# A change to a kernel

A Trainium2 kernel in raw Bass. Each change is traced through the code before it is run; then its result is given, and at the end why.

## The inputs

From the reference program:

~~~python
kernel_name = 'mk_conv_preact_d4_conv_nchw16_r2_52a106'
~~~

The reference program's inputs, by name, type and shape:

~~~text
x: float32 [8, 16, 64, 64]
L0_conv_W: float32 [4, 4, 48, 48, 3, 3]
L0_conv_b: float32 [4, 4, 48]
L1_conv_weight: float32 [16, 16, 3, 3]
L2_conv_base_weight: float32 [16, 16, 9, 9]
L2_conv_spline_weight: float32 [16, 16, 9, 9, 8]
L2_conv_spline_scaler: float32 [16, 16, 9, 9]
L2_conv_bias_weight: float32 [16]
L3_conv_combinator: float32 [16, 144]
L3_conv_bias: float32 [16]
~~~

## The kernel

This version passes the check below. Parts that the changes do not touch are left out, as marked.

~~~python
from contextlib import ExitStack
import numpy as np
import concourse.bass as bass
from concourse import mybir
P = 128
C = 16
WD = 64
HT = 64
PIX = 512
B = 8
K3 = 3
NG = 3
KC = K3 * C
TAPS = 9
TRIPLE = 3
# ... lines 16 to 21 stand in the diff
CB_COLUMNS = 48
# ... lines 23 to 25 left out
PAIRS = 5
RQ = 16
RX = 32
RW = RX + 1
TS = RQ * RW
EVEN = (RQ + 1) * RW
PATCH = EVEN + TS
HOFF = EVEN
SEG = 1 + EVEN + TS
LEAD = 1 + TS
HALF = B // 2
PIECE = 2 * SEG
SLOTS_K = 4
# ... lines 39 to 44 left out
TOP = 1 + EVEN
# ... lines 46 to 54 left out
        self.rows = 6 * C if self.m == 3 else P
# ... lines 56 to 59 left out
    cells = []
# ... lines 61 to 89 left out
        first = 576 if kind == "33" else 0
# ... lines 91 to 123 left out
CLEARS = [(0, 1536), (1536, 3072), (3072, 4416), (4416, 5760), (5760, W2_SIZE)]
L3_AT = W2_SIZE
def build(nc, x, l0w, l0b, l1w, l2base, l2spline, l2scale, l2bias, l3w, l3bias, consts, out):
    F32, F32R = mybir.dt.float32, mybir.dt.float32r
    ALU, ACT = mybir.AluOpType, mybir.ActivationFunctionType
    cells = lattice()
# ... lines 130 to 132 left out
    for cell in cells:
# ... lines 134 to 137 left out
    LAT = nc.dram_tensor("lattice", (n_rows, 2 * SEG), F32, kind="Internal").ap()
    LATS = LAT.rearrange("x (s f) -> (x s) f", s=2)
    TP = {}
    for cell in cells:
# ... lines 142 to 150 left out
    for cell in cells:
# ... lines 152 to 158 left out
        cell = cells[s // B]
# ... lines 160 to 166 left out
    def chunks_to(i):
        s = piece_step(i)
        return chunks_before[s] + cells[s // B].chunks * (i - pieces_before[s] + 1) // cells[s // B].pieces
    TURN_STEPS = {(k, 2): f"cell{k + 2}" for k in range(9)}
    TURN_STEPS.update({(9, 0): "cell11", (9, 3): "cell12", (10, 2): "cell13", (11, 2): "cell14", (12, 2): "cell15"})
# ... lines 172 to 177 stand in the diff
    for name in TURNS:
        if name == "kan":
            total += 16 * 4
        elif name.startswith("cell"):
            total += 16 * 8 * len(TP[int(name[4:])])
        tp_after[name] = total
# ... lines 184 to 188 left out
    EVENT_AT = {event: n + 2 for n, event in enumerate(EVENTS)}
    ctx = ExitStack()
    with ctx:
        def sb(name, shape, dt=F32):
            return ctx.enter_context(nc.sbuf_tensor(name, shape, dt))
        def sem(name):
            return ctx.enter_context(nc.semaphore(name))
        X = sb("X", [P, B, PIX])
        S = sb("S", [P, SLOTS_K * PIECE + SLOTS_S * SSLOT])
        F = sb("F", [P, SLOTS_F * 2 * PIECE], F32R)
        WA = sb("WA", [P, WA_SIZE], F32R)
        WX = sb("WX", [P, 8 * P + 1600], F32R)
        W3 = sb("W3", [P, 2, 4, P], F32R)
        KS = sb("KS", [P, 1782])
        RAW = [sb(f"RAW{i}", [NG * C, NG * C * 9]) for i in range(2)]
        RAW_ONE = [sb(f"RAW_ONE{i}", [C, C * 9]) for i in range(2)]
        KAN = sb("KAN", [P, FEATS * K3, KC])
        OT = sb("OT", [4 * C, 2, RQ, WD])
        G = sb("G", [P, P])
        CB = sb("CB", [P, CB_COLUMNS])
        IDF = sb("IDF", [NG * C, NG * C])
        BN_IN = sb("BN_IN", [NG * C, C])
        BN_REP = sb("BN_REP", [NG * C, YI, C])
        BIAS = sb("BIAS", [P, NC])
        OB_IN = sb("OB_IN", [2, C])
        OB_REP = sb("OB_REP", [2, YI, C])
        OB = sb("OB", [P, 2])
        STATS = sb("STATS", [P, B, 6])
        MV = sb("MV", [P, B, 2])
# ... lines 218 to 221 left out
        OWN = CB[:, BASES + 5 + YI:BASES + 5 + 2 * YI]
# ... lines 223 to 225 left out
        RS = sb("RS", [P, B])
        NBI = sb("NBI", [P, B])
        EDGE = sb("EDGE", [P, 4, BASES])
        EDGE_HI = sb("EDGE_HI", [P, BASES], F32R)
        EDGE_ROW = sb("EDGE_ROW", [P, PAIRS - 1, 2])
        W1 = WX[:, 0:8 * P].rearrange("p (a t m) -> p a t m", a=2, m=P)
# ... lines 232 to 239 stand in the diff
        KAN_FLAT = KAN[:, :, :].rearrange("p q k -> p (q k)")
        NS1 = [KAN_FLAT[:, r * TS:(r + 1) * TS] for r in range(2)]
        NS = [KS[:, r * TS:(r + 1) * TS] for r in range(2)]
        SILU = KS[:, 2 * TS:3 * TS]
# ... lines 244 to 254 left out
        def wide(a):
            return a.rearrange("p (y w) -> p y w", w=RW)
        def pixels(a):
            return a.rearrange("p (y w) -> p y w", w=RX)
# ... lines 259 to 270 left out
        LAST_BANK = PB[3:5]
# ... lines 272 to 281 stand in the diff
        kan_ready = sem("kan_ready")
        pool_step = sem("pool_step")
        pool_const = sem("pool_const")
# ... lines 285 to 291 stand in the diff
        wa_clear = sem("wa_clear")
        ns_clear = sem("ns_clear")
# ... lines 294 to 300 stand in the diff
        w1_loaded, w2_loaded, w3_loaded = sem("w1_loaded"), sem("w2_loaded"), sem("w3_loaded")
        mv_ready = sem("mv_ready")
        group_ready = sem("group_ready")
# ... lines 304 to 310 stand in the diff
        raw_read = sem("raw_read")
# ... lines 312 to 328 left out
        edge_ready, edge_step, edge_done = sem("edge_ready"), sem("edge_step"), sem("edge_done")
# ... lines 330 to 335 left out
        def dma_total(dmas):
            return 16 * len(list(dmas))
        def raw_slot(s):
            first = halves_before[s] % SLOTS_K * PIECE
            return flat[:, first:first + cells[s // B].halves * PIECE]
        def raw_view(s, h):
            cell, raw = cells[s // B], raw_slot(s)
            if cell.kind == "33":
                return raw.rearrange("p (t f) -> p t f", t=4)[:, :, h * HOFF:h * HOFF + LEAD]
            return raw[0:cell.in_rows, 0:COLUMNS[cell.kind]]
        def piece_view(s, h, part):
            cell, slot = cells[s // B], (pieces_before[s] + h) % SLOTS_F
# ... lines 348 to 357 stand in the diff
            return target_row(p, b, o, r)
        def row_loads(rows, k, g, b):
            even, odd = (source_row(k, g, b, r) for r in range(2))
            if odd == even + C:
# ... lines 362 to 366 left out
            even, odd = (LAT[first:first + C].rearrange("c (s f) -> c s f", s=2) for first in (even, odd))
# ... lines 368 to 371 left out
        def patch_loads(even_rows, odd_rows, k, g, b):
            even, odd = (LATS[2 * first:2 * first + HALO] for first in (source_row(k, g, b, r) for r in range(2)))
# ... lines 374 to 376 left out
        def input_loads(s):
            k, b = divmod(s, B)
            cell, raw = cells[k], raw_slot(s)
            for g in range(cell.n_in):
# ... lines 381 to 383 left out
                else:
                    even, odd = (raw[(r * n + g % 2) * HALO:(r * n + g % 2 + 1) * HALO, t * PATCH:(t + 1) * PATCH]
                                 for r in range(2))
                    yield from patch_loads(even, odd, k, g, b)
        def output_stores(s):
            k, b = divmod(s, B)
            cell, st = cells[k], staged(s)
            if cell.m == 3:
                first = target_row(k, b, 0, 0)
                yield LAT[first:first + 3 * HALO], st[0:3 * HALO, 1:1 + 2 * SEG]
            elif cell.m == 2:
                first = target_row(k, b, 0, 0)
                for s2 in range(2):
                    yield (LAT[first:first + 4 * C, s2 * SEG:(s2 + 1) * SEG],
# ... lines 398 to 403 stand in the diff
            for s in range(2):
                for h in range(2):
                    rows = s * 4 * C + h * HALO
                    if h == 0:
                        yield dst[:, s * SEG:s * SEG + EVEN + s], st[rows:rows + HALO, 1 - s:TOP]
                    else:
                        yield dst[:, s * SEG + EVEN + s:(s + 1) * SEG], st[rows:rows + HALO, 1:2 + TS - s]
# ... lines 411 to 425 left out
        def taps_view(name, part):
            rows, size, skip, n, step, first, run = taps_shape(name)
# ... lines 428 to 460 left out
        def cell_spread(cell):
            def to(rows, at, n, t=None):
                dst = WA[rows, W_AT[cell.k] + at:W_AT[cell.k] + at + n].bitcast(F32)
                return dst if t is None else dst.rearrange("p (t f) -> p t f", t=t)
            low, high, every = slice(0, 4 * C), slice(4 * C, P), slice(0, P)
            taps = TP[cell.k][0]
            if cell.m == 3:
                if cell.n_in == 3:
                    for part in range(2):
                        for g, rows in enumerate((low, high)):
                            yield to(rows, part * 288, 288), taps[part, :, g]
                at, g = (576, 2) if cell.n_in == 3 else (0, 0)
                for rows in (low, high):
                    yield to(rows, at, 288), taps[0, :, g]
                yield to(low, at + 288, 192), taps[1, :, g, :, 96:288]
                yield to(high, at + 288, 96), taps[1, :, g, :, 0:96]
            elif cell.kind == "22":
                for part in range(2):
                    src = taps[part].rearrange("r g c s (t f) -> (r g c s) t f", t=4)
                    for dy in range(2):
                        yield to(every, (part * 2 + dy) * 2 * P, 2 * P, 4), src[:, :, dy * 2 * HALO:(dy + 1) * 2 * HALO]
            elif cell.kind == "12":
                hi, lo = (taps[part].rearrange("r g c s (t f) -> (r g c s) t f", t=4) for part in range(2))
                for dy in range(2):
                    cols = slice(dy * 2 * HALO, (dy + 1) * 2 * HALO)
                    for rows in (low, high):
                        yield to(rows, dy * 2 * P, 2 * P, 4), hi[:, :, cols]
                    yield to(low, (4 + dy) * P, P, 2), lo[:, 0:2, cols]
                    yield to(high, (4 + dy) * P, P, 2), lo[:, 2:4, cols]
            else:
                for part in range(2):
                    src = taps[part].rearrange("r g c s (u f) -> (r g c s) u f", u=4)
                    for dy in range(3):
                        yield to(every, (part * 3 + dy) * 2 * P, 2 * P, 4), src[:, :, dy * HALO:dy * HALO + 4 * C]
                if cell.n_in == 3:
                    hi, lo = (TP[cell.k][1][part].rearrange("r g c s (u f) -> (r g c s) u f", u=4) for part in range(2))
                    for dy in range(3):
                        cols = slice(dy * HALO, dy * HALO + 4 * C)
                        for rows in (low, high):
                            yield to(rows, (12 + dy * 2) * P, 2 * P, 4), hi[:, :, cols]
                        yield to(low, (18 + dy) * P, P, 2), lo[:, 0:2, cols]
                        yield to(high, (18 + dy) * P, P, 2), lo[:, 2:4, cols]
# ... lines 503 to 518 left out
        def kan_spread(what):
            def blocks(first, n):
                return W2[:, first:first + n * 4 * 4 * C].bitcast(F32).rearrange("p (u f) -> p u f", f=4 * C)
            for part in range(2):
                for s in range(2):
                    src = TPK[part, s].rearrange("p (u f) -> p u f", f=C)
                    if what == part:
                        for y in range(4):
                            first, last = max(y - 1, 0), min(y + 1, 3)
# ... lines 528 to 531 left out
                    if what == 2:
                        for odd in range(2):
                            n = PAIRS - odd
                            for side in range(2):
                                row, y = odd * 4 * C + side * HALO + s * C, 3 * side
                                yield (blocks(halo_weights(part, 0, 0), n)[row:row + C, :, y * C:(y + 1) * C],
                                       src[2 * side * C:(2 * side + 1) * C, odd * 4 * PAIRS:(odd * PAIRS + n) * 4])
        def share(n, b, parts):
            b = min(max(b, 0), parts)
            return n * b // parts
        w_after = {}
        for par in range(2):
            n = 0
            for cell in cells[par::2]:
                n += dma_total(cell_spread(cell))
                w_after[cell.k] = n
        W2_DMAS = sum(dma_total(kan_spread(what)) for what in range(3))
        def started(b):
# ... lines 550 to 576 left out
        def out_dmas(b):
            for y in range(4):
# ... lines 579 to 589 stand in the diff
            sp.dma_start(RAW_ONE[0][:, :], l1w.rearrange("o i k d -> o (i k d)")).then_inc(single_loaded, 16)
# ... lines 591 to 596 stand in the diff
                for dst, src in image_halos(F1[:, z, :, 0:TS], F1[:, z, :, TS:2 * TS], True):
                    sp.dma_start(dst, src).then_inc(l1_halo[z], 16)
            def store_outputs(s):
                if s // B < NC - 1:
                    sp.wait_ge(evac_done, chunks_before[s + 1])
                    for dst, src in output_stores(s):
                        sp.dma_start(dst, src).then_inc(image_stored[s % B], 16)
            for s in range(STEPS):
                k, b = divmod(s, B)
                q, before = halves_before[s] % SLOTS_K, last_user[s]
                if before is not None and COPIES[cells[before // B].kind]:
                    sp.wait_ge(raw_read, copied_before[before + 1])
                elif before is not None:
                    sp.wait_ge(lo_ready, pieces_before[before + 1])
# ... lines 611 to 617 stand in the diff
                    sp.dma_start(dst, src).then_inc(image_loaded[q], 16)
                if s >= STORE_LAG:
                    store_outputs(s - STORE_LAG)
                if (k, b) in RAW_STEPS:
                    sp.wait_ge(turned, TURN_AT[f"cell{RAW_STEPS[k, b] - 2}"])
# ... lines 623 to 647 left out
            sp.wait_ge(l3_clear, 2)
            l3_halos(B - 2)
            l3_halos(B - 1)
            for b in range(B - 3, B):
                sp.wait_ge(out_staged, b + 1)
                for dst, src in list(out_dmas(b))[0:2]:
                    sp.dma_start(dst, src).then_inc(stored[b % 2], 16)
            for b in range(B - 2, B):
# ... lines 656 to 669 stand in the diff
                pool.wait_ge(pool_norm, n)
                pool.tensor_tensor(NBI[:, images], GM[:, par, 0], RS[:, images], ALU.mult).then_inc(norm_ready, 1)
# ... lines 672 to 687 left out
            def spread_cell(k, b, parts):
                if b == 0:
                    pool.wait_ge(tp_stored, tp_after[f"cell{k}"])
                dmas = list(cell_spread(cells[k]))
                for dst, src in dmas[share(len(dmas), b, parts):share(len(dmas), b + 1, parts)]:
                    pool.dma_start(dst, src).then_inc(w_loaded[k % 2], 16)
# ... lines 694 to 748 left out
            def clear_w2(n):
                first, last = CLEARS[n]
                pool.memset(W2[:, first:last].bitcast(F32), 0.0).then_inc(w2_clear, 1)
            def spread_kan(what, b, parts):
                if b == 0:
                    pool.wait_ge(tp_stored, tp_after["kan"])
                    pool.wait_ge(w2_clear, (3, 4, 5)[what])
                dmas = list(kan_spread(what))
# ... lines 757 to 770 stand in the diff
                    pool.wait_ge(out_done, chunks_before[s])
# ... lines 772 to 779 stand in the diff
                if k == 5 and b == 3:
# ... lines 781 to 789 left out
                    kan_mask(range(4, 8))
# ... lines 791 to 796 stand in the diff
                    spread_cell(13, b, 8)
                for name, at in (("circular", 5 * B + 6), ("conv", 9 * B + 7)):
                    if at <= s < at + 3:
                        spread_single(name, s - at)
# ... lines 801 to 869 left out
            for b in range(B - 2, B):
# ... lines 871 to 884 stand in the diff
                act.wait_ge(turned, n)
                act.activation(taps_view(name, 0), turned_view(name), ACT.Copy).then_inc(turned_hi, 1)
            def normalise(dst, src, b, rows=slice(0, P)):
                return act.activation(dst, src, ACT.Identity, bias=NBI[rows, b:b + 1], scale=RS[rows, b:b + 1])
# ... lines 889 to 900 left out
            def evacuate(s, chunks):
# ... lines 902 to 904 left out
                for c in chunks:
                    n = chunks_before[s] + c
                    at = 1 + (c // 2 * HOFF + c % 2 * (SEG + 1) if cell.m == 3 else c * HOFF)
# ... lines 908 to 910 left out
            def l1_rows(j):
# ... lines 912 to 922 left out
                if j >= SLOTS_1:
# ... lines 924 to 946 stand in the diff
                if s >= SLOTS_S and (s - SLOTS_S) // B < NC - 1:
# ... lines 948 to 952 left out
                for h in range(cell.pieces):
                    ahead = pieces_before[s] + h + 2
                    if ahead < TOTP:
                        split_hi(piece_step(ahead), ahead - pieces_before[piece_step(ahead)])
# ... lines 957 to 962 stand in the diff
            def kan_image(b):
                act.wait_ge(norm_ready, EVENT_AT[1, b])
# ... lines 965 to 1040 left out
        @block.vector
# ... lines 1042 to 1094 stand in the diff
                nc.vector.tensor_tensor(NV[:, cols], m, m, ALU.mult).then_inc(dve_step, 1)
                dve.wait_ge(dve_step, next(steps))
                nc.vector.scalar_tensor_tensor(VE[:, cols], NV[:, cols], -1.0, v, ALU.mult, ALU.subtract)\
                    .then_inc(nv_ready, 1)
            def image_stats(blk, b):
                par = EVENT_AT[blk, b] % B
                nc.vector.bn_stats(STATS[:, par], X[:, b]).then_inc(dve_step, 1)
                dve.wait_ge(dve_step, next(steps))
                nc.vector.bn_aggr(MV[:, par], STATS[:, par]).then_inc(dve_step, 1)
                dve.wait_ge(dve_step, next(steps))
                squares(slice(par, par + 1))
            def tail(blk, b):
                n = EVENT_AT[blk, b]
# ... lines 1108 to 1115 stand in the diff
            for g in range(NG):
                rows = slice(32 * g, 32 * (g + 1))
# ... lines 1118 to 1120 left out
            last.then_inc(dve_step, 1)
            dve.wait_ge(dve_step, next(steps))
            for r in (0, 3):
                nc.vector.scalar_tensor_tensor(bias[:, 0:3, r], bank[:, 0:3, r, RIGHT], SIDE[:, 0:1], bias[:, 0:3, r],
                                               ALU.mult, ALU.add)
# ... lines 1126 to 1156 stand in the diff
                slot = i % SLOTS_F
# ... lines 1158 to 1160 left out
                if own is None:
                    last = nc.vector.tensor_tensor(lo, raw, hi, ALU.subtract)
                elif cell.kind == "33":
                    nc.vector.tensor_tensor(lo[:, 0:2], raw[:, 0:2], hi[:, 0:2], ALU.subtract)
                    last = nc.vector.tensor_tensor(lo[0:4 * C, 2:4], raw[0:4 * C, 2:4], hi[0:4 * C, 2:4],
                                                   ALU.subtract)
                else:
                    nc.vector.tensor_tensor(lo[:, 0:own], raw[:, 0:own], hi[:, 0:own], ALU.subtract)
                    last = nc.vector.tensor_tensor(lo[0:4 * C, own:], raw[0:4 * C, own:], hi[0:4 * C, own:],
# ... lines 1170 to 1188 left out
            for s in range(STEPS):
                k, b = divmod(s, B)
                for ahead in range(pieces_before[s] + 2, min(pieces_before[s + 1] + 2, TOTP)):
# ... lines 1192 to 1198 stand in the diff
                    dve.wait_ge(added[0], b + 1)
# ... lines 1200 to 1218 left out
            def last_update(b):
# ... lines 1220 to 1224 left out
                for s in range(2):
                    rows = slice(s * 4 * C, (s + 1) * 4 * C)
                    last = nc.vector.scalar_tensor_tensor(
# ... lines 1228 to 1230 left out
            def feature_lo(n):
# ... lines 1232 to 1235 left out
                for odd in range(2):
                    last = nc.vector.scalar_tensor_tensor(to[:, odd, :, 1], full[:, odd], 0.0,
# ... lines 1238 to 1306 left out
            last_update(B - 2)
# ... lines 1308 to 1315 stand in the diff
                pe.wait_ge(nv_ready, max(1, n - 2))
                pe.wait_ge(turned_lo, len(TURNS))
                pe.wait_ge(mv_ready, n)
                nc.tensor.matmul(STAT_BANK[n % 2][:, 2 * par:2 * par + 2], G[:, :], MV[:, par, :],
                                 start=True, stop=True).then_inc(group_ready, 1)
            def turn(name):
                n = TURN_AT[name]
                if n > 1:
                    pe.wait_ge(turned_lo, n - 1)
                view = turned_view(name)
                if name == "kan":
                    pe.wait_ge(kan_ready, 2)
                    for t in range(FEATS):
                        for dx in range(K3):
                            last = nc.tensor.matmul(view[:, order_at(t), (2 - dx) * C:(3 - dx) * C],
                                                    KAN[:, t * K3 + dx, :], REP, start=True, stop=True)
                elif name in ("circular", "conv"):
                    pe.wait_ge(single_loaded, 32)
                    raw = RAW_ONE[0][:, :].rearrange("o (c t) -> o t c", t=TAPS) if name == "circular" \
                        else RAW_ONE[1][:, :].rearrange("o (t c) -> o t c", t=TAPS)
                    for q in range(TAPS):
                        ky, kx = divmod(q, K3)
                        tap = TAPS - 1 - q if name == "circular" else q
                        last = nc.tensor.matmul(view[:, 2 - kx, (2 - ky) * C:(3 - ky) * C], raw[:, tap, :],
                                                IDF[0:C, 0:C], start=True, stop=True)
                else:
                    k = int(name[4:])
                    cell = cells[k]
                    pe.wait_ge(raw_loaded[k % 2], 16 * (k // 2 + 1))
                    raw = RAW[k % 2][:, :].rearrange("o (i t) -> o t i", t=TAPS)
                    groups = [g for g, _, _ in cell.outs]
                    step = groups[1] - groups[0] if cell.m > 1 else 1
                    pick = IDF[:, :].rearrange("o (g c) -> o g c", c=C)[:, groups[0]:groups[-1] + 1:step]
                    for q in range(TAPS):
                        ky, kx = divmod(q, K3)
                        if cell.m == 3:
                            to = view.rearrange("p (x o) f -> p x o f", o=3)[:, kx, :, (2 - ky) * C:(3 - ky) * C]
                        elif cell.m == 2:
                            to = view[:, 2 - kx, (2 - ky) * HALO:(3 - ky) * HALO]
                        else:
                            to = view[:, 2 - kx, (2 - ky) * C:(3 - ky) * C]
                        last = nc.tensor.matmul(to, raw[:, q, 0:cell.n_in * C], pick, start=True, stop=True)
                last.then_inc(turned, 1)
# ... lines 1359 to 1365 left out
            def at_shift(tile, rows, dx):
                return [wide(tile[0:rows, part])[:, :, dx:dx + RX] for part in range(2)]
            def cell_step(s):
                k, b = divmod(s, B)
                cell = cells[k]
                if b == 0:
                    pe.wait_ge(w_loaded[k % 2], w_after[k])
                per_piece = cell.chunks // cell.pieces
                for p in range(cell.pieces):
                    i = pieces_before[s] + p
                    pe.wait_ge(hi_ready, i + 1)
                    pe.wait_ge(lo_ready, i + 1)
                    for c in range(per_piece):
# ... lines 1379 to 1384 left out
                        for j, (part, at, rows, tile) in enumerate(todo):
                            first = W_AT[k] + tile
# ... lines 1387 to 1397 left out
            def l1_step(j):
# ... lines 1399 to 1401 left out
                if j >= 2:
# ... lines 1403 to 1417 stand in the diff
                if (k, b) in TURN_STEPS:
                    turn(TURN_STEPS[k, b])
                if k == NC - 1:
                    if b == 0:
                        pe.wait_ge(w1_loaded, dma_total(single_spread(W1)))
                        pe.wait_ge(bias_ready, 1)
# ... lines 1424 to 1506 left out
    at = P + NG * C
# ... lines 1508 to 1524 left out
    rows = np.arange(3 * HALO)
# ... lines 1526 to 1539 left out
    consts = shape_constants()
# ... lines 1541 to 1546 left out
~~~

## The check

Each version is built for the chip and then run in the instruction-level simulator with its race detector on. The run must end, and the outputs must be finite and agree with the reference within bounds. A version can fail by a data race, a semaphore race, a deadlock, NaN or inf, wrong values, a read of memory that it has not written, or a refusal by the build. The simulator fills memory that was never written with NaN and refuses most reads of bytes that still belong to an earlier tile.

## Change 1, to the kernel above

~~~diff
--- before.py
+++ after.py
@@ -16,6 +16,8 @@
 HALO = 2 * C
 YI = 8
 YB = 8
+XPARTS = 4
+FIRST = 2
 BASES = 8
 NJ = 2
 FEATS = BASES + 1
@@ -172,6 +174,8 @@
     TURN_STEPS.update({(5, 5): "circular", (9, 6): "conv", (10, 5): "kan"})
     RAW_STEPS = {(k, 4): k + 3 for k in range(9)}
     RAW_STEPS.update({(8, 6): 12, (9, 4): 13, (10, 0): 14, (10, 6): 15})
+    X_LOADS = {(7, 2): 0, (8, 1): 1, (8, 5): 2, (11, 3): 3, (12, 3): 4, (13, 1): 5, (13, 5): 6, (14, 2): 7}
+    X_SPLITS = {(k, b + 2): image for (k, b), image in X_LOADS.items()}
     TURNS = ["cell0", "cell1"] + [TURN_STEPS[step] for step in sorted(TURN_STEPS)]
     TURN_AT = {name: n + 1 for n, name in enumerate(TURNS)}
     tp_after, total = {}, 0
@@ -232,8 +236,9 @@
         WT = WX[0:KC, 8 * P:8 * P + 1600].rearrange("p (a f) -> p a f", a=2)
         flat = S[:, :]
         ST = flat[:, SLOTS_K * PIECE:SLOTS_K * PIECE + SLOTS_S * SSLOT].rearrange("p (z f) -> p z f", z=SLOTS_S)
-        XROW = flat[:, 0:HALF * RQ * WD].rearrange("p (i y w) -> p i y w", i=HALF, w=WD)
-        XS = KS[:, 0:3 * TOP].rearrange("p (z f) -> p z f", z=3)
+        XC = X[:, :, :].rearrange("p b f -> p (b f)")
+        XN = flat[:, 2 * PIECE:4 * PIECE]
+        PAIR_MEAN = KS[:, 0:P]
         FP = F[:, :].rearrange("p (s a f) -> p s a f", s=SLOTS_F, a=2)
         FZ = F[:, :].rearrange("p (s f) -> p s f", s=SLOTS_F)
         F1 = FZ[:, :, 2 * PATCH:2 * PATCH + 4 * TS].rearrange("p s (a f) -> p s a f", a=2)
@@ -272,10 +277,10 @@
         BIAS_BANK = PB[0]
         STAT_BANK = (PB[7], PB[2])
         TR_BANK = PB[7]
-        x_loaded = [sem(f"x_loaded{i}") for i in range(HALF)]
-        x_loaded_pool = [sem(f"x_loaded_pool{i}") for i in range(HALF)]
+        channel_loaded = [sem(f"channel_loaded{i}") for i in range(XPARTS)]
+        x_loaded = [sem(f"x_loaded{i}") for i in range(2)]
         x_split, x_split_act = sem("x_split"), sem("x_split_act")
-        const_loaded = sem("const_loaded")
+        idf_loaded, const_loaded, bias_loaded = sem("idf_loaded"), sem("const_loaded"), sem("bias_loaded")
         raw_loaded = [sem("raw_loaded0"), sem("raw_loaded1")]
         single_loaded = sem("single_loaded")
         kan_loaded = sem("kan_loaded")
@@ -285,7 +290,7 @@
         bias_rep = sem("bias_rep")
         bias_done = sem("bias_done")
         bias_ready = sem("bias_ready")
-        st_clear = sem("st_clear")
+        st_clear, xn_clear = sem("st_clear"), sem("xn_clear")
         kr_clear = sem("kr_clear")
         wt_clear = sem("wt_clear")
         w2_clear = sem("w2_clear")
@@ -294,7 +299,7 @@
         ns3_clear = sem("ns3_clear")
         l3_clear = sem("l3_clear")
         image_stored = [sem(f"image_stored{b}") for b in range(B)]
-        input_stored = [sem(f"input_stored{b}") for b in range(B)]
+        input_stored = [sem(f"input_stored{i}") for i in range(2)]
         image_loaded = [sem(f"image_loaded{q}") for q in range(SLOTS_K)]
         tp_stored = sem("tp_stored")
         w_loaded = [sem("w_loaded0"), sem("w_loaded1")]
@@ -304,7 +309,7 @@
         nv_ready = sem("nv_ready")
         pool_norm = sem("pool_norm")
         norm_ready = sem("norm_ready")
-        xn_ready = sem("xn_ready")
+        xn_act, xn_dve = sem("xn_act"), sem("xn_dve")
         dve_step = sem("dve_step")
         hi_ready = sem("hi_ready")
         lo_ready = sem("lo_ready")
@@ -348,10 +353,20 @@
             first = part * (PATCH if cell.kind == "21" else PIECE)
             to = FZ[0:cell.in_rows, slot, first:first + COLUMNS[cell.kind]]
             return to.rearrange("p (t f) -> p t f", t=4) if cell.kind == "33" else to
+        def xn_rows(r, s, h):
+            at = r * PIECE + s * (SEG + 1) + h * EVEN
+            return wide(XN[:, at:at + TS])[:, :, 0:RX]
+        def channel_rows(r, s, h):
+            return XC.rearrange("p (q h r w s) -> p h r s q w", h=2, r=2, w=RX, s=2)[:, h, r, s]
+        def row_halves(b, s):
+            return OT[:, b % 2].rearrange("p y (w s) -> p s y w", s=2)[:, s]
+        XN_ORDER = [(r, s, h) for r in range(2) for s in range(2) for h in range(2)]
         def staged(s):
             return ST[:, s % SLOTS_S]
         def target_row(p, b, o, r):
-            m = 1 if p is None else cells[p].m
+            if p is None:
+                return r * B * C + b * C
+            m = cells[p].m
             return first_row[p] + b * m * HALO + (r * m + o if m < 3 else 2 * o + r) * C
         def source_row(k, g, b, r):
             p, o = source_of[k, g]
@@ -398,6 +413,10 @@
                            st[s2 * 4 * C:(s2 + 1) * 4 * C, 1 - s2:1 - s2 + SEG])
             else:
                 yield from image_store(k, b, st)
+        def input_stores(i):
+            rows = slice(0, FIRST * C) if i == 0 else slice(FIRST * C, P)
+            for r in range(2):
+                yield LAT[r * P + rows.start:r * P + rows.stop], XN[rows, r * PIECE:(r + 1) * PIECE]
         def image_store(p, b, st):
             first = target_row(p, b, 0, 0)
             dst = LAT[first:first + HALO]
@@ -579,11 +598,9 @@
                 yield out[b].rearrange("c (q r) w -> r c q w", r=4)[y], OT[y * C:(y + 1) * C, b % 2]
         @block.sync
         def _(sp):
-            xv = x.rearrange("b c (q r) w -> b r c q w", r=4)
-            for b in range(B):
-                for y in range(2):
-                    rows = b % 2 * 4 * C + y * C
-                    sp.dma_start(XROW[rows:rows + C, b // 2], xv[b, y]).then_inc(x_loaded[b // 2], 16)
+            xc, n = x.rearrange("b c h w -> (b c) (h w)"), HT * WD // XPARTS
+            for i in range(XPARTS):
+                sp.dma_start(XC[:, i * n:(i + 1) * n], xc[:, i * n:(i + 1) * n]).then_inc(channel_loaded[i], 16)
             def load_taps(k):
                 sp.dma_start(RAW[k % 2][:, :], l0w[k // 4, k % 4].rearrange("o i k d -> o (i k d)"))\
                   .then_inc(raw_loaded[k % 2], 16)
@@ -591,6 +608,13 @@
             sp.dma_start(RAW_ONE[1][:, :], l3w).then_inc(single_loaded, 16)
             sp.wait_ge(turned, TURN_AT["cell0"])
             load_taps(2)
+            sp.wait_ge(tp_stored, tp_after["cell0"])
+            for dst, src in cell_spread(cells[0]):
+                sp.dma_start(dst, src).then_inc(w_loaded[0], 16)
+            sp.wait_ge(xn_act, 1)
+            sp.wait_ge(xn_dve, 1)
+            for dst, src in input_stores(0):
+                sp.dma_start(dst, src).then_inc(input_stored[0], 16)
             def l1_halos(j):
                 z = j % SLOTS_1
                 sp.wait_ge(l1_lo, j + 1)
@@ -611,7 +635,7 @@
                 if s == 4 * B:
                     sp.wait_ge(kr_clear, 4)
                 if k == 0:
-                    sp.wait_ge(input_stored[b], 4 * 16)
+                    sp.wait_ge(input_stored[0 if b < FIRST else 1], 2 * 16)
                 else:
                     sp.wait_ge(image_stored[b], 16 * stores_before[k])
                 for dst, src in input_loads(s):
@@ -656,14 +680,17 @@
                 sp.wait_ge(stored[b % 2], sync_stores(b))
         @block.gpsimd
         def _(pool):
-            xv = x.rearrange("b c (q r) w -> b r c q w", r=4)
-            for b in range(B):
-                for y in range(2, 4):
-                    rows = b % 2 * 4 * C + y * C
-                    pool.dma_start(XROW[rows:rows + C, b // 2], xv[b, y]).then_inc(x_loaded_pool[b // 2], 16)
             pool.memset(TWOS[:, :], 2.0)
             pool.memset(NHALF[:, :], -0.5).then_inc(pool_const, 1)
+            pool.memset(ST[:, :, :], 0.0).then_inc(st_clear, 1)
             pool.wait_ge(pool_const, 1)
+            def load_x(b):
+                xv = x.rearrange("b c (q r) w -> b r c q w", r=4)
+                if b >= 2:
+                    pool.wait_ge(x_split, b - 1)
+                    pool.wait_ge(x_split_act, b - 1)
+                for y in range(4):
+                    pool.dma_start(OT[y * C:(y + 1) * C, b % 2], xv[b, y]).then_inc(x_loaded[b % 2], 16)
             def norm(par, images, n):
                 pool.wait_ge(nv_ready, n)
                 pool.tensor_tensor(RS[:, images], VE[:, par], NHALF[:, par], ALU.pow).then_inc(pool_norm, 1)
@@ -757,14 +784,13 @@
                 for dst, src in dmas[share(len(dmas), b, parts):share(len(dmas), b + 1, parts)]:
                     pool.dma_start(dst, src).then_inc(w2_loaded, 16)
             store_taps("cell0")
+            norm(slice(1, 2), slice(0, 1), 1)
             clear_taps("cell1")
-            spread_cell(0, 0, 1)
+            pool.wait_ge(xn_act, 1)
+            pool.wait_ge(xn_dve, 1)
+            for dst, src in input_stores(1):
+                pool.dma_start(dst, src).then_inc(input_stored[1], 16)
             store_taps("cell1")
-            norm(slice(0, B), slice(0, B), 1)
-            for b in range(B):
-                pool.wait_ge(xn_ready, b + 1)
-                for dst, src in image_store(None, b, XS[:, b % 3]):
-                    pool.dma_start(dst, src).then_inc(input_stored[b], 16)
             for s in range(STEPS):
                 k, b = divmod(s, B)
                 if b == 0 and k:
@@ -772,8 +798,6 @@
                 if (k, b) in TURN_STEPS:
                     clear_taps(TURN_STEPS[k, b])
                 if k == 5 and b == 0:
-                    for image in range(B):
-                        pool.wait_ge(input_stored[image], 4 * 16)
                     load_kan(range(4))
                 if k == 5 and b == 1:
                     load_kan(range(4, 8))
@@ -791,6 +815,8 @@
                 if k in (1, 2) and b in (1, 3):
                     half = 2 * (k - 1) + b // 2
                     pool.memset(flat[4 * C:P, half * PIECE:(half + 1) * PIECE], 0.0).then_inc(kr_clear, 1)
+                if (k, b) in X_LOADS:
+                    load_x(X_LOADS[k, b])
                 if k + 1 < NC and k != 12:
                     spread_cell(k + 1, b, 5)
                 if k == 11:
@@ -871,14 +897,14 @@
                 pool.wait_ge(stored_pool[b % 2], pool_stores(b))
         @block.scalar
         def _(act):
-            act.dma_start(IDF[:, :], consts[0:NG * C, P:P + NG * C]).then_inc(const_loaded, 16)
-            for k in range(2):
-                act.dma_start(RAW[k][:, :], l0w[0, k].rearrange("o i k d -> o (i k d)")).then_inc(raw_loaded[k], 16)
-            act.dma_start(BN_IN[:, :], l0b.rearrange("a r (g c) -> (a r g) c", c=C)).then_inc(const_loaded, 16)
+            act.dma_start(RAW[0][:, :], l0w[0, 0].rearrange("o i k d -> o (i k d)")).then_inc(raw_loaded[0], 16)
+            act.dma_start(IDF[:, :], consts[0:NG * C, P:P + NG * C]).then_inc(idf_loaded, 16)
             act.dma_start(CB[:, :], consts[:, P + NG * C:P + NG * C + CB_COLUMNS]).then_inc(const_loaded, 16)
             act.dma_start(G[:, :], consts[:, 0:P]).then_inc(const_loaded, 16)
-            act.dma_start(OB_IN[0:1, :], l2bias.rearrange("(a c) -> a c", a=1)).then_inc(const_loaded, 16)
-            act.dma_start(OB_IN[1:2, :], l3bias.rearrange("(a c) -> a c", a=1)).then_inc(const_loaded, 16)
+            act.dma_start(RAW[1][:, :], l0w[0, 1].rearrange("o i k d -> o (i k d)")).then_inc(raw_loaded[1], 16)
+            act.dma_start(BN_IN[:, :], l0b.rearrange("a r (g c) -> (a r g) c", c=C)).then_inc(bias_loaded, 16)
+            act.dma_start(OB_IN[0:1, :], l2bias.rearrange("(a c) -> a c", a=1)).then_inc(bias_loaded, 16)
+            act.dma_start(OB_IN[1:2, :], l3bias.rearrange("(a c) -> a c", a=1)).then_inc(bias_loaded, 16)
             def turned_hi_part(name):
                 n = TURN_AT[name]
                 act.wait_ge(wt_clear, n)
@@ -924,23 +950,16 @@
                     act.wait_ge(l1_done, j - SLOTS_1 + 1)
                 act.activation(F1[:, z, 0, 0:TS], ns, ACT.Copy).then_inc(l1_hi, 1)
             turned_hi_part("cell0")
-            for i in range(HALF):
-                act.wait_ge(x_loaded[i], 4 * 16)
-                act.wait_ge(x_loaded_pool[i], 4 * 16)
-                for s in range(2):
-                    last = act.activation(X[s * 4 * C:(s + 1) * 4 * C, 2 * i + 1].rearrange("p (y w) -> p y w", w=RX),
-                                          XROW[4 * C:P, i].rearrange("p y (w s) -> p s y w", s=2)[:, s], ACT.Copy)
-                last.then_inc(x_split_act, 1)
+            act.wait_ge(norm_ready, 1)
+            act.wait_ge(xn_clear, 1)
+            for r, s, h in XN_ORDER[0::2]:
+                last = normalise(xn_rows(r, s, h), channel_rows(r, s, h), 0)
+            last.then_inc(xn_act, 1)
             turned_hi_part("cell1")
-            act.wait_ge(st_clear, 1)
-            for b in range(B):
-                act.wait_ge(norm_ready, 1)
-                if b >= 3:
-                    act.wait_ge(input_stored[b - 3], 4 * 16)
-                normalise(wide(XS[:, b % 3, 1:1 + TS])[:, :, 0:RX], pixels(X[:, b]), b).then_inc(xn_ready, 1)
-            act.wait_ge(bias_ready, 1)
             for i in range(2):
                 split_hi(piece_step(i), i - pieces_before[piece_step(i)])
+            act.wait_ge(st_clear, 1)
+            act.wait_ge(bias_ready, 1)
             for s in range(STEPS):
                 k, b = divmod(s, B)
                 cell = cells[k]
@@ -957,6 +976,11 @@
                     evacuate(s, range(h * part, (h + 1) * part))
                 if (k, b) in TURN_STEPS:
                     turned_hi_part(TURN_STEPS[k, b])
+                if (k, b) in X_SPLITS:
+                    image = X_SPLITS[k, b]
+                    act.wait_ge(x_loaded[image % 2], 4 * 16 * (image // 2 + 1))
+                    act.wait_ge(xn_dve, 1)
+                    act.activation(pixels(X[4 * C:P, image]), row_halves(image, 1), ACT.Copy).then_inc(x_split_act, 1)
                 if k == NC - 1 and b >= 2:
                     l1_rows(b - 2)
             l1_rows(B - 2)
@@ -1042,53 +1066,26 @@
         def _(dve):
             steps = iter(range(1, 10000))
             nc.vector.memset(WT[:, :, :].bitcast(F32), 0.0).then_inc(wt_clear, 1)
-            nc.vector.memset(XS[:, :, :], 0.0)
-            gaps = flat[:, 2 * PIECE:4 * PIECE].rearrange("p (t f) -> p t f", t=4)
-            nc.vector.memset(gaps[:, :, LEAD:HOFF], 0.0)
-            for first in (960, 2016, 2496, 2976):
-                nc.vector.memset(WA[4 * C:P, first:first + 96].bitcast(F32), 0.0)
-            nc.vector.memset(W1[4 * C:P, :, 2:4].bitcast(F32), 0.0)
-            nc.vector.memset(W3[4 * C:P, :, 2:4].bitcast(F32), 0.0).then_inc(wa_clear, 1)
-            nc.vector.memset(ST[:, :, :], 0.0).then_inc(st_clear, 1)
+            nc.vector.memset(XN, 0.0).then_inc(xn_clear, 1)
+            def clear_weights():
+                for first in (960, 2016, 2496, 2976):
+                    nc.vector.memset(WA[4 * C:P, first:first + 96].bitcast(F32), 0.0)
+                nc.vector.memset(W1[4 * C:P, :, 2:4].bitcast(F32), 0.0)
+                nc.vector.memset(W3[4 * C:P, :, 2:4].bitcast(F32), 0.0).then_inc(wa_clear, 1)
             def turned_lo_part(name):
                 dve.wait_ge(turned_hi, TURN_AT[name])
                 nc.vector.tensor_tensor(taps_view(name, 1), turned_view(name), taps_view(name, 0).bitcast(F32),
                                         ALU.subtract).then_inc(turned_lo, 1)
-            dve.wait_ge(const_loaded, 6 * 16)
-            for yi in range(YI):
-                nc.vector.tensor_copy(BN_REP[:, yi], BN_IN[:, :])
-                last = nc.vector.tensor_copy(OB_REP[:, yi], OB_IN[:, :])
-            last.then_inc(bias_rep, 1)
             turned_lo_part("cell0")
-            for i in range(HALF):
-                dve.wait_ge(x_loaded[i], 4 * 16)
-                dve.wait_ge(x_loaded_pool[i], 4 * 16)
-                for s in range(2):
-                    last = nc.vector.tensor_copy(X[s * 4 * C:(s + 1) * 4 * C, 2 * i].rearrange("p (y w) -> p y w", w=RX),
-                                                 XROW[0:4 * C, i].rearrange("p y (w s) -> p s y w", s=2)[:, s])
-                last.then_inc(x_split, 1)
-            turned_lo_part("cell1")
-            for b in range(B):
-                if b % 2:
-                    dve.wait_ge(x_split_act, b // 2 + 1)
-                else:
-                    dve.wait_ge(x_split, b // 2 + 1)
-                last = nc.vector.bn_stats(STATS[:, b], X[:, b])
-            last.then_inc(dve_step, 1)
-            dve.wait_ge(dve_step, next(steps))
-            for b in range(B):
-                last = nc.vector.bn_aggr(MV[:, b], STATS[:, b])
-            last.then_inc(dve_step, 1)
-            dve.wait_ge(dve_step, next(steps))
             def squares(cols):
                 m, v = MV[:, cols, 0], MV[:, cols, 1]
                 nc.vector.tensor_tensor(NV[:, cols], m, m, ALU.mult).then_inc(dve_step, 1)
                 dve.wait_ge(dve_step, next(steps))
                 nc.vector.scalar_tensor_tensor(v, v, GN_EPS, NV[:, cols], ALU.add, ALU.add).then_inc(mv_ready, 1)
-            def group_stats(cols, n):
+            def group_stats(cols, n, scale=-1.0):
                 dve.wait_ge(group_ready, n)
                 g = GM[:, cols, :].rearrange("p b a -> p (b a)")
-                nc.vector.tensor_scalar(g, STAT_BANK[n % 2][:, 2 * cols.start:2 * cols.stop], -1.0, None, ALU.mult)\
+                nc.vector.tensor_scalar(g, STAT_BANK[n % 2][:, 2 * cols.start:2 * cols.stop], scale, None, ALU.mult)\
                     .then_inc(dve_step, 1)
                 dve.wait_ge(dve_step, next(steps))
                 m, v = GM[:, cols, 0], GM[:, cols, 1]
@@ -1108,8 +1105,32 @@
                 if n > B:
                     dve.wait_ge(norm_ready, n - B)
                 group_stats(slice(n % B, n % B + 1), n)
-            squares(slice(0, B))
-            group_stats(slice(0, B), 1)
+            dve.wait_ge(const_loaded, 2 * 16)
+            nc.vector.tensor_tensor(PAIR_MEAN.rearrange("p (b c) -> p b c", c=C),
+                                    G[:, :].rearrange("p (b c) -> p b c", c=C),
+                                    OWN.rearrange("p (b c) -> p b c", c=1).broadcast_to([P, B, C]), ALU.mult)
+            for b in range(B):
+                if b % 2 == 0:
+                    dve.wait_ge(channel_loaded[b // 2], 16)
+                last = nc.vector.bn_stats(STATS[:, b], XC[:, b * PIX:(b + 1) * PIX])
+            last.then_inc(dve_step, 1)
+            dve.wait_ge(dve_step, next(steps))
+            nc.vector.bn_aggr(MV[:, 1], STATS[:, :, :]).then_inc(dve_step, 1)
+            dve.wait_ge(dve_step, next(steps))
+            squares(slice(1, 2))
+            group_stats(slice(1, 2), 1, -8.0)
+            dve.wait_ge(norm_ready, 1)
+            for r, s, h in XN_ORDER[1::2]:
+                last = nc.vector.tensor_scalar(xn_rows(r, s, h), channel_rows(r, s, h), RS[:, 0:1], NBI[:, 0:1],
+                                               ALU.mult, ALU.add)
+            last.then_inc(xn_dve, 1)
+            dve.wait_ge(bias_loaded, 3 * 16)
+            for yi in range(YI):
+                nc.vector.tensor_copy(BN_REP[:, yi], BN_IN[:, :])
+                last = nc.vector.tensor_copy(OB_REP[:, yi], OB_IN[:, :])
+            last.then_inc(bias_rep, 1)
+            turned_lo_part("cell1")
+            clear_weights()
             dve.wait_ge(bias_done, 1)
             bank = BIAS_BANK[:, 0:NG * C].rearrange("p (a r g) -> p a r g", a=4, r=4)
             bias = BIAS[:, :].rearrange("p (a r) -> p a r", a=4)
@@ -1126,31 +1147,32 @@
             nc.vector.tensor_copy(bias[:, 3, 0:3], bank[:, 3, 0:3, DOWN])
             nc.vector.tensor_copy(bias[:, 3, 3:4], bank[:, 3, 3:4, RIGHT])
             nc.vector.tensor_copy(OB[:, :], BIAS_BANK[:, 64:66]).then_inc(bias_ready, 1)
-            u, w, f, cube = (EDGE[:, i, :] for i in range(4))
-            nc.vector.scalar_tensor_tensor(f, CB[:, 0:BASES], -1.0, CB[:, 0:BASES], ALU.mult, ALU.max)\
-                .then_inc(dve_step, 1)
-            dve.wait_ge(dve_step, next(steps))
-            nc.vector.tensor_scalar(u, f, 2.0, 2.0, ALU.min, ALU.subtract)
-            nc.vector.tensor_scalar(w, f, 1.0, 1.0, ALU.min, ALU.subtract).then_inc(dve_step, 1)
-            dve.wait_ge(dve_step, next(steps))
-            nc.vector.tensor_tensor(f, u, u, ALU.mult)
-            nc.vector.tensor_tensor(cube, w, w, ALU.mult).then_inc(dve_step, 1)
-            dve.wait_ge(dve_step, next(steps))
-            nc.vector.tensor_tensor(f, f, u, ALU.mult)
-            nc.vector.scalar_tensor_tensor(cube, cube, 4.0, w, ALU.mult, ALU.mult).then_inc(dve_step, 1)
-            dve.wait_ge(dve_step, next(steps))
-            nc.vector.tensor_tensor(f, cube, f, ALU.subtract).then_inc(dve_step, 1)
-            dve.wait_ge(dve_step, next(steps))
-            nc.vector.tensor_copy(EDGE_HI[:, :], f).then_inc(dve_step, 1)
-            dve.wait_ge(dve_step, next(steps))
-            nc.vector.tensor_tensor(cube, f, EDGE_HI[:, :].bitcast(F32), ALU.subtract).then_inc(dve_step, 1)
-            dve.wait_ge(dve_step, next(steps))
-            for part, value in enumerate((EDGE_HI[:, :].bitcast(F32), cube)):
-                for odd in range(2):
-                    rows = slice(odd * 4 * C, (odd + 1) * 4 * C)
-                    last = nc.vector.tensor_copy(EDGE_ROW[rows, :, part],
-                                                 value[rows].rearrange("p (t o) -> p t o", o=2)[:, :, odd])
-            last.then_inc(edge_ready, 1)
+            def edge_values():
+                u, w, f, cube = (EDGE[:, i, :] for i in range(4))
+                nc.vector.scalar_tensor_tensor(f, CB[:, 0:BASES], -1.0, CB[:, 0:BASES], ALU.mult, ALU.max)\
+                    .then_inc(dve_step, 1)
+                dve.wait_ge(dve_step, next(steps))
+                nc.vector.tensor_scalar(u, f, 2.0, 2.0, ALU.min, ALU.subtract)
+                nc.vector.tensor_scalar(w, f, 1.0, 1.0, ALU.min, ALU.subtract).then_inc(dve_step, 1)
+                dve.wait_ge(dve_step, next(steps))
+                nc.vector.tensor_tensor(f, u, u, ALU.mult)
+                nc.vector.tensor_tensor(cube, w, w, ALU.mult).then_inc(dve_step, 1)
+                dve.wait_ge(dve_step, next(steps))
+                nc.vector.tensor_tensor(f, f, u, ALU.mult)
+                nc.vector.scalar_tensor_tensor(cube, cube, 4.0, w, ALU.mult, ALU.mult).then_inc(dve_step, 1)
+                dve.wait_ge(dve_step, next(steps))
+                nc.vector.tensor_tensor(f, cube, f, ALU.subtract).then_inc(dve_step, 1)
+                dve.wait_ge(dve_step, next(steps))
+                nc.vector.tensor_copy(EDGE_HI[:, :], f).then_inc(dve_step, 1)
+                dve.wait_ge(dve_step, next(steps))
+                nc.vector.tensor_tensor(cube, f, EDGE_HI[:, :].bitcast(F32), ALU.subtract).then_inc(dve_step, 1)
+                dve.wait_ge(dve_step, next(steps))
+                for part, value in enumerate((EDGE_HI[:, :].bitcast(F32), cube)):
+                    for odd in range(2):
+                        rows = slice(odd * 4 * C, (odd + 1) * 4 * C)
+                        last = nc.vector.tensor_copy(EDGE_ROW[rows, :, part],
+                                                     value[rows].rearrange("p (t o) -> p t o", o=2)[:, :, odd])
+                last.then_inc(edge_ready, 1)
             def split_lo(i):
                 s = piece_step(i)
                 cell, h = cells[s // B], i - pieces_before[s]
@@ -1192,7 +1214,16 @@
                     split_lo(ahead)
                 if (k, b) in TURN_STEPS:
                     turned_lo_part(TURN_STEPS[k, b])
+                if (k, b) == (6, 0):
+                    edge_values()
+                if (k, b) in X_SPLITS:
+                    image = X_SPLITS[k, b]
+                    dve.wait_ge(x_loaded[image % 2], 4 * 16 * (image // 2 + 1))
+                    dve.wait_ge(xn_act, 1)
+                    nc.vector.tensor_copy(pixels(X[0:4 * C, image]), row_halves(image, 0)).then_inc(x_split, 1)
                 if k == NC - 1:
+                    dve.wait_ge(x_split, b + 1)
+                    dve.wait_ge(x_split_act, b + 1)
                     dve.wait_ge(evac_done, chunks_before[s + 1])
                     nc.vector.tensor_tensor(pixels(X[:, b]), pixels(X[:, b]),
                                             wide(staged(s)[:, 1:1 + TS])[:, :, 0:RX], ALU.add).then_inc(added[0], 1)
@@ -1308,8 +1339,7 @@
             last_update(B - 1)
         @block.tensor
         def _(pe):
-            pe.wait_ge(const_loaded, 6 * 16)
-            pe.wait_ge(wa_clear, 1)
+            pe.wait_ge(idf_loaded, 16)
             def group_means(blk, b):
                 n = EVENT_AT[blk, b]
                 par = n % B
@@ -1403,15 +1433,16 @@
                     pe.wait_ge(added[1], j - 1)
                 single_step(OUT_BANK[j % 2], W1, F1[:, z, :, 0:TS], F1[:, z, :, TS:2 * TS]).then_inc(l1_done, 1)
             turn("cell0")
+            pe.wait_ge(mv_ready, 1)
+            nc.tensor.matmul(STAT_BANK[1][:, 2:4], PAIR_MEAN, MV[:, 1, :],
+                             start=True, stop=True).then_inc(group_ready, 1)
+            turn("cell1")
             pe.wait_ge(bias_rep, 1)
             nc.tensor.matmul(BIAS_BANK[:, 0:NG * C], BN_REP[:, :, :].rearrange("k y c -> k (y c)"), IDF[:, :],
                              start=True, stop=True)
             nc.tensor.matmul(BIAS_BANK[:, 64:66], OB_REP[:, :, :].rearrange("k y c -> k (y c)"), IDF[0:2, 0:2],
                              start=True, stop=True).then_inc(bias_done, 1)
-            turn("cell1")
-            pe.wait_ge(mv_ready, 1)
-            nc.tensor.matmul(STAT_BANK[1][:, 0:2 * B], G[:, :], MV[:, :, :].rearrange("p b a -> p (b a)"),
-                             start=True, stop=True).then_inc(group_ready, 1)
+            pe.wait_ge(wa_clear, 1)
             for s in range(STEPS):
                 k, b = divmod(s, B)
                 cell_step(s)
~~~

### Trace

1. Hunks in order.
- Constants `XPARTS = 4`, `FIRST = 2`; maps `X_LOADS`, `X_SPLITS` (same keys moved by two images).
- Views: `XC` (flat X), `XN` (`flat[:, 2*PIECE:4*PIECE]`), `PAIR_MEAN` (`KS[:, 0:P]`) replace `XROW`, `XS`.
- Semaphores: `channel_loaded`, two `x_loaded`, split constant semaphores, `xn_clear`, `xn_act`, `xn_dve`, two `input_stored`.
- Helpers `xn_rows`, `channel_rows`, `row_halves`, `input_stores`; a new input row in `target_row`.
- SP: four x loads, cell 0's spread, `input_stores(0)`, the k = 0 wait.
- Pool: ST clear, `load_x` into OT, reordered prologue, an `input_stored` wait removed before `load_kan`.
- ACT: load order, normalise into XN, later X splits.
- DVE: statistics through `PAIR_MEAN`, XN, late `edge_values`, late X copies, reordered clears.
- PE: `idf_loaded`, the statistics matmul, then cell1 and bias, then `wa_clear`.

2. Channel layout and loads. XC partition b*16+c holds 4096 floats, and each of four DMAs fills 1024 columns under its own semaphore. `bn_stats` trips 0 and 1 need part 0, trip 6 waits part 3, and trip 7 reads columns 3584:4096 of that part. No `bn_stats` piece reads ahead of its load. `bn_aggr` merges eight equal pieces into `MV[:, 1]`, with a `dve_step` wait on either side.

3. Does the statistics product give the right mean? `PAIR_MEAN` is G times OWN broadcast over C. G formerly averaged over eight row groups and a channel group; limiting the sum to one image block gives one eighth of that image's mean, so `scale=-8.0` yields the negated mean and second moment. `VE = -NV - v` is then variance plus eps, and `NBI = GM*RS` is -mean*rstd. OWN's contents are set on omitted lines; its name and its eight columns fit a block indicator. G and CB are the only `const_loaded` DMAs, and 2*16 is exact. PE reads `PAIR_MEAN` after `mv_ready`, incremented later on the in-order DVE queue. The Trainium skill states VectorE's queue is strict FIFO.

4. Columns and banks for event 1. PE writes `STAT_BANK[1][:, 2:4]`, DVE reads `2*1:2*2`, and Pool uses VE and GM column 1 with RS column 0. Event 9 reuses column 1 after `norm_ready` 1. Turns use `PB[7]`, this matmul `PB[2]`. No bank is shared here.

5. Do XN rows match the old LAT layout? SEG = 1090, EVEN = 561, TS = 528, PIECE = 2180. Old `image_store` put pixels at 0 and 561 for s=0, and at 1091 and 1652 for s=1. `xn_rows` gives s*1091 + h*561: identical. The last end is 2180+1091+561+528 = 4360, exactly XN's width. `channel_rows` decodes h = 4q+2h+r, w = 2w+s, as the old y = 2h+r. ACT takes h=0 and DVE h=1, disjoint bytes. ACT waits `xn_clear`; DVE cleared XN itself earlier. Padding stays zero.

6. LAT rows. `target_row(None)` is r*128+b*16; `input_stores` writes r*128+rows. Rows 0:32 serve images 0 and 1, rows 32:128 the others. Two DMAs each give 32, matching `2 * 16`. `patch_loads` addresses each parity separately through `2*first`, so separated parities work.

7. Could an early load overwrite XN while it is being stored? Images 0 and 1 go to slots 0 and 1 if cell 0 takes one half each: the patch kinds take at most 2*PATCH = 2178 columns, within one PIECE. The cell table is omitted, but the printed views fit one half. Image 2 reaches slot 2 only after `input_stored[1]`, while `input_stored[0]` was awaited earlier.

8. Removed `gaps` memset. Columns 529:561 and 1619:1651 in slots 2 and 3 now lie in XN, fully cleared. In slots 0 and 1 the old XROW data is gone, yet the patch loads cover columns 0:2178 on their rows, `kr_clear` covers partitions 64:128, and `raw_view` skips these columns. Closed by these lines.

9. SP waits `tp_stored >= tp_after["cell0"]`. Could cell1's stores supply part of that count, now that Pool no longer waits inside `spread_cell(0, 0, 1)`? `clear_taps("cell1")` precedes `store_taps("cell1")` and overwrites the single WT buffer that cell0's stores read; its body is omitted, but it must follow those reads. No printed line shows the wait, so this is a residual risk rather than a finding. The count on `w_loaded[0]` is unchanged.

10. Prologue cycle check. PE turn cell0, ACT hi, DVE lo; DVE statistics, `mv_ready`, PE matmul, `group_ready`, `nv_ready`, Pool norm, ACT and DVE XN. Then Pool's clear lets ACT do cell1, and PE has already turned cell1 before waiting `bias_rep`. DVE sets `bias_rep` before waiting on cell1's hi. SP's input loads follow both XN semaphores, then ACT's `split_hi`. No cycle appears.

11. Bias bank: does the first cell overwrite `PB[0]` while DVE reads it? `cell_step` waits `lo_ready`, and DVE issues the split after reading bias, so the order holds. ACT waits `bias_ready` and `st_clear` before evacuating.

12. Weight clears moved. `clear_weights` touches partitions 64:128 at 960 and later offsets; for a 3-in 3-out cell the high spread ends at 576+288+96 = 960, so the cleared columns are not spread targets. PE waits `wa_clear` before step 0.

13. Late X. `load_x` image 2 waits both splits >= 1, releasing OT slot 0; image 7 waits 6, releasing slot 1. Waits run 64*(image//2+1): image 0 64, image 7 256. Writes into X follow XN reads through `xn_dve` on ACT and `xn_act` on DVE. Step (15,0) follows split 7 at (14,4). Final use of OT comes after DVE's `evac_done` wait for cell 15, which ACT reaches past its last OT read.

14. `edge_values` at (6,0) draws `steps` in program order; its consumer is omitted, and KAN's turn comes at (10,5). For KS, Pool's k = 5 entry waits `out_done`, well after PE read `PAIR_MEAN`.

15. No printed line leads to a failure. The riskiest new access is the load of slots 2 and 3 over XN, closed by `sp.wait_ge(input_stored[0 if b < FIRST else 1], 2 * 16)`. Omitted waits on `tp_stored` and `edge_ready` remain the doubt. The forecast is a pass.

Verdict before the run: it passes the check (chance of passing: 77 in 100).

### Result

The version read memory that it had not written, or went out of bounds.

~~~text
RuntimeError: Attempt to read data for sbuf tensor S (id: 7) accessed memory that's partially uninitialized
~~~

## Trying a fix

The message reports a read of `S` that touches unwritten bytes; it gives no instruction or column. The old loads filled `XROW = flat[:, 0:4096]`, while the deleted `gaps` memset wrote columns `LEAD:HOFF` (529:561) of each 1090-column tile only in slots 2 and 3. The matching gaps of slots 0 and 1, starting at 529, 1619, 2709 and 3799, all lay below 4096, so `XROW` initialised them. The change moves x into `X` and clears only `XN`, which is slots 2 and 3. Step 8 took loads and `raw_view` to cover this; likely a left-out load or split leaves or spans the gaps. Slots 2 and 3 previously needed nothing but gap clears in the prologue, so slots 0 and 1 need the same, before the SP loads. DVE's prologue supplies that order through `xn_dve`.

~~~diff
--- before.py
+++ after.py
@@ -1067,4 +1067,6 @@
             steps = iter(range(1, 10000))
             nc.vector.memset(WT[:, :, :].bitcast(F32), 0.0).then_inc(wt_clear, 1)
+            gaps = flat[:, 0:2 * PIECE].rearrange("p (t f) -> p t f", t=4)
+            nc.vector.memset(gaps[:, :, LEAD:HOFF], 0.0)
             nc.vector.memset(XN, 0.0).then_inc(xn_clear, 1)
             def clear_weights():
~~~

All four slots now start with written gaps, as before the change, and rotation gives slots 0 and 1 the same kinds of load and read as slots 2 and 3. SP waits for `xn_dve`, a later increment on the DVE queue, before any input load, so the memset adds no race or count. The left-out loads, the cell table, the `tp_stored` wait and any reader relying on the removed `XS` clear remain doubts, and a second fault may have been hidden. Chance of passing: 76 in 100.

The patched version stopped with an error in the simulator.

~~~text
RuntimeError: Attempt to update semaphore #145 w_loaded0 in software dma but it must start at 0 and instead its value is 128
~~~

### A second try, on top of the first

The run shows the first fault gone: the unwritten read of `S` no longer appears, and one it hid does. The message says `w_loaded0` must start at 0 for a software DMA but holds 128. SP now spreads cell 0, likely eight DMAs of 16, under `w_loaded[0]`; Pool's `spread_cell` for cell 2 then puts software DMAs on it. The added SP loop set this off. The SP spread needs a semaphore of its own, awaited by PE, and `w_after` must drop cell 0's share; returning the spread to Pool would undo the intent. No other changed semaphore mixes SP and Pool. Dropping the `XS` clear also leaves `KS` columns 128:1686, under `NS` and `SILU`, without their initial zeros, so as a precaution that clear returns outside `PAIR_MEAN`.

~~~diff
--- before.py
+++ after.py
@@ -304,4 +304,5 @@
         tp_stored = sem("tp_stored")
         w_loaded = [sem("w_loaded0"), sem("w_loaded1")]
+        w_first = sem("w_first")
         w1_loaded, w2_loaded, w3_loaded = sem("w1_loaded"), sem("w2_loaded"), sem("w3_loaded")
         mv_ready = sem("mv_ready")
@@ -563,5 +564,5 @@
             n = 0
             for cell in cells[par::2]:
-                n += dma_total(cell_spread(cell))
+                n += dma_total(cell_spread(cell)) if cell.k else 0
                 w_after[cell.k] = n
         W2_DMAS = sum(dma_total(kan_spread(what)) for what in range(3))
@@ -611,5 +612,5 @@
             sp.wait_ge(tp_stored, tp_after["cell0"])
             for dst, src in cell_spread(cells[0]):
-                sp.dma_start(dst, src).then_inc(w_loaded[0], 16)
+                sp.dma_start(dst, src).then_inc(w_first, 16)
             sp.wait_ge(xn_act, 1)
             sp.wait_ge(xn_dve, 1)
@@ -1069,4 +1070,5 @@
             gaps = flat[:, 0:2 * PIECE].rearrange("p (t f) -> p t f", t=4)
             nc.vector.memset(gaps[:, :, LEAD:HOFF], 0.0)
+            nc.vector.memset(KS[:, P:3 * TOP], 0.0)
             nc.vector.memset(XN, 0.0).then_inc(xn_clear, 1)
             def clear_weights():
@@ -1401,5 +1403,7 @@
                 k, b = divmod(s, B)
                 cell = cells[k]
-                if b == 0:
+                if s == 0:
+                    pe.wait_ge(w_first, dma_total(cell_spread(cells[0])))
+                elif b == 0:
                     pe.wait_ge(w_loaded[k % 2], w_after[k])
                 per_piece = cell.chunks // cell.pieces
~~~

`w_loaded[0]` is now raised by Pool alone, from 0, and its totals start at cell 2, while PE waits for every cell 0 DMA on `w_first`. The change removed more semaphores than the patch adds. The `KS` clear avoids `PAIR_MEAN` and precedes the XN handshakes. A left-out wait that assumes the old `w_after` totals, or a later race around the late x loads, could still fail the run, since the simulator stopped early. Chance of passing: 72 in 100.

The patched version passed the check.

The run confirms both repairs together, though not on a chip. `w_first` cures the shared count and keeps the SP spread; the gap clear may only satisfy the checker. No message named `KS`: that clear guesses at left-out readers, and it takes back part of dropping the `XS` clear. Like rotation in slots 0 and 1 also rested on the omitted cell table.

## Why change 1 failed

Two rules decide. Bytes of S must be written before they are read. A DMA semaphore must be 0 at its first DMA use, by the Trainium skill's DMA page; the second message applies this to the first software DMA on it, even where another queue raised it before. Before the change, Pool issued each cell spread.

The reader of the gaps is not printed; "33" `raw_view` steps over them. Before the change nothing printed zeroed the gaps of slots 0 and 1 on partitions 0:64 after `XROW` had put input pixels there, and that version passed, so the pass does not show that zeros are needed. Whether their clear cures a used value or only satisfies the checker is unclear, and so is harm on a chip.

The trace in hindsight. Step 8 went wrong. It saw that "in slots 0 and 1 the old XROW data is gone", then closed the point on three covers. `kr_clear` writes only partitions 64:128, during cells 1 and 2, and SP awaits it at `s == 4*B`; partitions 0:64 get nothing from it. The 0:2178 cover by patch loads holds only for the rows and blocks those loads target, and the body of `patch_loads` is partly omitted. `raw_view` skips the columns only for kind "33"; its other branch takes columns `0:COLUMNS[cell.kind]` without a break, and omitted lines may read them too. The removed memset was the clue, since it served exactly the pair of slots that `XROW` did not reach.

Step 9 called the count on `w_loaded[0]` unchanged. The total was, but its issuer was not: SP had raised it before Pool's first use. The second run refused exactly that. Step 15's "No printed line leads to a failure" is false for the same reason: the SP loop and Pool's `spread_cell`, both on `w_loaded[0]`, are printed. Step 9's `tp_stored` doubt concerns lines that the patched version leaves alone, and it passed.

To carry over. When a change moves a staging buffer off shared SBUF, list every column and partition it had incidentally initialised, and match the old padding memsets against the new ones slot by slot. When it moves DMAs to another queue, check that each semaphore on which Pool issues software DMAs is still 0 at the first of them.
